# A change to a kernel

A Trainium2 kernel in raw Bass for eight cores. Each change is traced through the code before it is run; then its result is given, and at the end why.

## The inputs

From the reference program:

~~~python
kernel_name = 'mk_cond_resid_d1_seqx_r4_a0b8fd'
_drawn_inputs = setup_inputs
def setup_inputs(seed: int=0):
    np.random.seed(seed)
    _w = jnp.asarray
    def _rec_inputs():
        import jax
        import jax.numpy as jnp
        _rk = jax.random.key(seed)
        x = -0.000125 + 0.9999 * jax.random.normal(jax.random.fold_in(_rk, 1), (32, 256, 256), jnp.float32)
        _lenS = 256 - jax.random.randint(jax.random.fold_in(_rk, 7), (32,), 0, max(1, 256 // 4) + 1, jnp.int32)
        _lenS2 = 256 - jax.random.randint(jax.random.fold_in(_rk, 8), (32,), 0, max(1, 256 // 4) + 1, jnp.int32)
        cond_1024 = -0.00493535 + 1.00056 * jax.random.normal(jax.random.fold_in(_rk, 11), (32, 256), jnp.float32)
        return (x, cond_1024)
    x, cond_1024 = _rec_inputs()
    def _L0_cond_setup():
        import jax, jax.numpy as jnp
        import numpy as np
        import math
        N, T, D, H = (64, 128, 256, 256)
        key = jax.random.key(seed)
        k1, k2, k3, k4 = jax.random.split(key, 4)
        x = jax.random.normal(k1, (N, T, D), dtype=jnp.float32)
        h0 = jax.random.normal(k2, (N, H), dtype=jnp.float32)
        Wx = jax.random.normal(k3, (D, 4 * H), dtype=jnp.float32) / math.sqrt(D)
        Wh = jax.random.normal(k4, (H, 4 * H), dtype=jnp.float32) / math.sqrt(H)
        b = jnp.zeros((4 * H,), dtype=jnp.float32)
        return {'x': x, 'h0': h0, 'Wx': Wx, 'Wh': Wh, 'b': b}
    _L0_cond_all = _L0_cond_setup()
    _L0_cond_in = {k: v for k, v in _L0_cond_all.items() if k in ('Wx', 'Wh', 'b')}
    del _L0_cond_all
    return {'x': x, 'cond_1024': cond_1024, 'L0_cond_Wx': _L0_cond_in['Wx'], 'L0_cond_Wh': _L0_cond_in['Wh'], 'L0_cond_b': _L0_cond_in['b']}
def setup_inputs(seed=0):
    import zlib
    import numpy as np
    out = dict(_drawn_inputs(seed))
    spreads = {'L0_cond_b': (0.0, 0.1)}
    factors = {'cond_1024': 4.679}
    for name, (base, spread) in spreads.items():
        noise = np.random.default_rng([zlib.crc32(name.encode()), seed]).standard_normal(out[name].shape)
        drawn = base * np.exp(spread * noise) if base else spread * noise
        out[name] = jnp.asarray(drawn.astype(out[name].dtype))
    for name, factor in factors.items():
        out[name] = (out[name] * factor).astype(out[name].dtype)
    return out
~~~

## The kernel

This version passes the check below.

~~~python
from contextlib import ExitStack, contextmanager
import concourse.bass as bass
from concourse import mybir
F32 = mybir.dt.float32
F16 = mybir.dt.float16
BF16 = mybir.dt.bfloat16
F32R = mybir.dt.float32r
I32 = mybir.dt.int32
ACT = mybir.ActivationFunctionType
ALU = mybir.AluOpType
AX_X = mybir.AxisListType.X
CORES = 8
P = 128
B, T, D, H = 32, 256, 256, 256
GATES = 4
ROWS = B // CORES
SEGMENTS = 16
SEG_LEN = T // SEGMENTS
COLS = SEGMENTS * ROWS
BLOCKS = H // P
REGIONS = GATES * BLOCKS
GATE_I, GATE_F, GATE_O, GATE_G = range(GATES)
ORDER = tuple((gate, m) for m in range(BLOCKS) for gate in (GATE_I, GATE_F, GATE_G)) + ((GATE_O, 0), (GATE_O, 1))
R_IFG = (range(0, 3), range(3, 6))
R_O = range(6, 8)
PARTS = 3
HALF = SEG_LEN // 2
BANKS = 8
GATE_BANKS = 3
TILE_BANKS = BANKS - GATE_BANKS
BANK = 512
WARM_ENTRY = 8
WARM_UP = 20
BRIDGE = (3, 8)
TOP_BANK = 1
H_SCALE = 2.0 ** 14
W_TOP = 2.0 ** 14
W_LEAST = 2.0 ** -20
EXPONENT = 0x7F800000
TOLERANCE = 2.0 ** -19
DELTA_LIMIT = 2.0 ** -10 * H_SCALE
DELTA_CHUNK = 4
DELTA_CHUNKS = SEG_LEN // DELTA_CHUNK
PLAN = [(HALF, SEG_LEN), (0, 3 * SEG_LEN // 4), (0, 0), (0, 0)]
GENERAL = [(0, 0)] * SEGMENTS
COARSE_STEP, DIRECT_STEP, DELTA_STEP, GENERAL_STEP = range(4)
class Step:
    def __init__(self, t, sweep, place, kind, opens, last):
        self.t, self.sweep, self.place = t, sweep, place
        self.kind = kind
        self.coarse = kind == COARSE_STEP
        self.opens = opens
        self.last = last
        self.fresh = False
        self.h_count = 0
        self.hat_count = 0
        self.hat_needed = 0
def steps_of(plan, t0, sweep0, general):
    flat = [(n, place) for n, (first, _) in enumerate(plan) for place in range(first, SEG_LEN)]
    steps = []
    for at, (n, place) in enumerate(flat):
        kind = GENERAL_STEP if general else COARSE_STEP if place < plan[n][1] else DELTA_STEP
        if kind == DELTA_STEP and steps[-1].coarse:
            kind = DIRECT_STEP
        steps.append(Step(t0 + at, sweep0 + n, place, kind, place == plan[n][0] and sweep0 + n > 0, n == len(plan) - 1))
    for step, after in zip(steps, steps[1:]):
        step.fresh = after.kind in (COARSE_STEP, DIRECT_STEP)
    return steps
MAIN = steps_of(PLAN, 0, 0, False)
REST = steps_of(GENERAL, len(MAIN), len(PLAN), True)
LAST_SWEEP = len(PLAN) - 1
EXACT = [s for s in MAIN + REST if not s.fresh]
for number, s in enumerate(EXACT):
    s.h_count = number + 1
HATS = [s for s in MAIN if not s.fresh and s.sweep < LAST_SWEEP]
for number, s in enumerate(HATS):
    s.hat_count = number + 1
for s in MAIN:
    s.hat_needed = max([u.hat_count for u in HATS if u.place == s.place and u.sweep < s.sweep], default=0)
FULL_FROM = {next(s.t for s in MAIN if not s.coarse): REGIONS,
             next(s.t for s in MAIN if not s.coarse and s.place < HALF): 2 * REGIONS}
WLO_PIECES = 8
WLO_AT = 4
W_PIECES = 2 * BLOCKS
CUT_BY_DVE = 2
COARSE, FULL = ([(half, r, full) for half in (1, 0) for r in range(REGIONS)] for full in (False, True))
TILES = COARSE + FULL
NUMBER = [(FULL if full else COARSE).index((half, r, full)) + 1 for half, r, full in TILES]
PRODUCTS = [(tile, kind, k) for tile in range(REGIONS, len(TILES)) for kind in (("hi", "lo", "cross") if TILES[tile][2] else ("hi",))
            for k in range(BLOCKS)]
STEP_PRODUCTS = [0,0]+[4]*4+[7]*9+[6]*5+[3]
assert sum(STEP_PRODUCTS) == len(PRODUCTS)
def products_of(t):
    before = sum(STEP_PRODUCTS[:t])
    return PRODUCTS[before:before + STEP_PRODUCTS[t]] if t < len(STEP_PRODUCTS) else []
def tiles_done(t, full):
    return [tile for tile, kind, k in (products_of(t - 1) if t > 0 else [])
            if TILES[tile][2] == full and k == BLOCKS - 1 and kind == ("cross" if full else "hi")]
WHOLE, FEW, REST_OF_HALF = slice(0, HALF), slice(0, HALF // 2), slice(HALF // 2, HALF)
COPIES = {"act": [(0, WHOLE), (1, WHOLE), (4, FEW), (2, WHOLE), (5, FEW), (7, FEW), (6, REST_OF_HALF), (5, REST_OF_HALF), (3, REST_OF_HALF)],
          "dve": [(3, FEW), (6, FEW), (7, REST_OF_HALF), (4, REST_OF_HALF)]}
FIRST_PRODUCTS = [(0, tile) for tile in range(5)] + [(1, 0), (1, 1), (1, 2), (0, 5), (1, 3), (0, 6), (1, 4), (0, 7), (1, 5), (1, 6), (1, 7)]
LATER_COARSE = [tile for tile in range(REGIONS, len(TILES)) if not TILES[tile][2]]
for tile in LATER_COARSE:
    COPIES["act" if NUMBER[tile] % 2 else "dve"].append((tile, WHOLE))
COARSE_FROM = {1: (range(REGIONS), FEW), HALF // 2: (range(REGIONS), REST_OF_HALF), HALF: (LATER_COARSE, WHOLE)}
STORE_ENDS = (4, 8, 12, 14, 15, 16)
def lstm_residual(nc, x, h0, Wx, Wh, bias, eye, out):
    ctx = ExitStack()
    with ctx:
        def sb(name, shape, dt=F32):
            return ctx.enter_context(nc.sbuf_tensor(name, shape, dt))
        def sem(name):
            return ctx.enter_context(nc.semaphore(name))
        wx_raw = sb("wx_raw", [P, BLOCKS, REGIONS, P])
        wx_hi = sb("wx_hi", [P, BLOCKS, REGIONS, P], F32R)
        wx_lo = sb("wx_lo", [P, BLOCKS, REGIONS, P], F32R)
        wh_raw = sb("wh_raw", [P, BLOCKS, REGIONS, P])
        wh_hi = sb("wh_hi", [P, BLOCKS, REGIONS, P], F16)
        wh_lo = sb("wh_lo", [P, BLOCKS, REGIONS, P], F16)
        bias_sb = sb("bias_sb", [P, REGIONS])
        eye_sb = sb("eye_sb", [P, P])
        eye_scaled = sb("eye_scaled", [P, P], F32R)
        eye_coarse = sb("eye_coarse", [P, P], BF16)
        w_max_of = sb("w_max_of", [P, W_PIECES + 1])
        w_max = sb("w_max", [P, 1])
        row_pow2 = sb("row_pow2", [P, 1])
        top_pow2 = sb("top_pow2", [1, 1])
        w_pow2 = sb("w_pow2", [P, 1])
        w_inv = sb("w_inv", [P, 1])
        w_scale = sb("w_scale", [P, 1])
        w_unscale = sb("w_unscale", [P, 1])
        full_scale = sb("full_scale", [P, 1])
        un_scale = sb("un_scale", [P, 1])
        h0_sb = sb("h0_sb", [P, BLOCKS * ROWS])
        h0_scaled = sb("h0_scaled", [P, BLOCKS * ROWS])
        h0_rest = sb("h0_rest", [P, BLOCKS * ROWS])
        h0_parts = sb("h0_parts", [P, PARTS, BLOCKS * ROWS], BF16)
        x_sb = sb("x_sb", [P, SEG_LEN, BLOCKS, COLS])
        x_hi = sb("x_hi", [P, BLOCKS, SEG_LEN, COLS], F32R)
        x_lo = sb("x_lo", [P, BLOCKS, SEG_LEN, COLS], F32R)
        xw_coarse = sb("xw_coarse", [P, SEG_LEN, REGIONS, COLS], F16)
        xw_hi = sb("xw_hi", [P, SEG_LEN, REGIONS, COLS], F32R)
        xw_lo = sb("xw_lo", [P, SEG_LEN, REGIONS, COLS], F32R)
        y_sb = sb("y_sb", [P, SEG_LEN, BLOCKS, COLS])
        h_hi = sb("h_hi", [P, BLOCKS, ROWS + COLS], F16)
        h_lo = sb("h_lo", [P, BLOCKS, ROWS + COLS], F16)
        h_hat = sb("h_hat", [P, SEG_LEN, BLOCKS, ROWS + COLS], F16)
        delta = sb("delta", [P, SEG_LEN, BLOCKS, ROWS + COLS], F16)
        c = sb("c", [P, BLOCKS, ROWS + COLS])
        h_f32 = [sb(f"h_f32_{s}", [P, SEG_LEN, BLOCKS, COLS]) for s in range(2)]
        sig_if = sb("sig_if", [P, BLOCKS, 2, COLS])
        prod = sb("prod", [P, BLOCKS, 2, COLS])
        tanh_g = sb("tanh_g", [P, BLOCKS, COLS])
        sig_o = sb("sig_o", [P, BLOCKS, COLS])
        tanh_c = sb("tanh_c", [P, BLOCKS, COLS])
        c_before = sb("c_before", [P, BLOCKS, COLS])
        apart = sb("apart", [P, 2, BLOCKS, COLS - ROWS])
        delta_max = sb("delta_max", [P, DELTA_CHUNKS])
        agrees = sb("agrees", [P, 2 * BLOCKS * (COLS - ROWS) + DELTA_CHUNKS])
        below = sb("below", [P, 2, BLOCKS, COLS - ROWS])
        all_agree = sb("all_agree", [P, 1], BF16)
        ones = sb("ones", [P, BANK], BF16)
        verdict = sb("verdict", [1, 1], I32)
        table = sb("table", [1, 1])
        psum = ctx.enter_context(nc.psum_tensor("psum", [P, BANKS, BANK], F32))
        s_wx = [sem(f"wx{k}_loaded") for k in range(BLOCKS)]
        s_wh = [[sem(f"wh{k}{part}_loaded") for part in range(2)] for k in range(BLOCKS)]
        s_x = [sem(f"x{half}_loaded") for half in range(2)]
        s_bias = sem("bias_loaded")
        s_small = sem("h0_loaded")
        s_eye_in = sem("eye_loaded")
        s_ones = sem("ones_ready")
        s_zero = sem("states_zeroed")
        s_wmax = sem("w_max_ready")
        s_row = sem("row_powers_in_one_row")
        s_row_max = sem("largest_row_power_ready")
        s_all_max = sem("largest_power_in_all_rows")
        s_scale = sem("scale_steps")
        s_eye_coarse = sem("eye_coarse_ready")
        s_eye = sem("eye_scaled_ready")
        s_wxhi = {e: sem(f"wx_hi_by_{e}") for e in ("dve", "act")}
        s_wxlo = sem("wx_lo_ready")
        s_whi = {e: sem(f"wh_hi_by_{e}") for e in ("dve", "act")}
        s_wlo = sem("wh_lo_ready")
        s_h0 = sem("h0_split_steps")
        s_xhi = [[sem(f"x_hi{half}{k}_ready") for k in range(BLOCKS)] for half in range(2)]
        s_xlo = [sem(f"x_lo{half}_ready") for half in range(2)]
        s_coarse_tile = sem("coarse_projection_in_psum")
        s_coarse = {e: sem(f"xw_coarse_by_{e}") for e in COPIES}
        s_tile = sem("projection_in_psum")
        s_xwhi = sem("xw_hi_ready")
        s_xwlo = sem("xw_lo_ready")
        s_ifg = [sem(f"ifg{m}_in_psum") for m in range(BLOCKS)]
        s_o = sem("o_in_psum")
        s_tanh_g = [sem(f"tanh_g{m}_ready") for m in range(BLOCKS)]
        s_sig_if = [sem(f"sig_if{m}_ready") for m in range(BLOCKS)]
        s_sig_o = sem("sig_o_ready")
        s_tanh_c = [sem(f"tanh_c{m}_ready") for m in range(BLOCKS)]
        s_prod = [sem(f"prod{m}_ready") for m in range(BLOCKS)]
        s_c = [sem(f"c{m}_ready") for m in range(BLOCKS)]
        s_hi = [sem(f"h_or_delta{m}_ready") for m in range(BLOCKS)]
        s_hat = sem("h_hat_renewed")
        s_h = [sem(f"h_f32_{m}_ready") for m in range(BLOCKS)]
        s_lo = [sem(f"h_lo{m}_ready") for m in range(BLOCKS)]
        s_before = sem("c_before_ready")
        s_y = sem("y_ready")
        s_stored = sem("y_stored")
        s_delta_max = sem("largest_delta_ready")
        s_check = sem("comparison_steps")
        s_count = sem("agreeing_partitions_counted")
        s_verdict = sem("verdict_ready")
        block = ctx.enter_context(nc.Block())
        N_STORES = len(STORE_ENDS)
        def own(tile, m):
            return tile[:, m, ROWS:ROWS + COLS]
        def agrees_of(part):
            size = BLOCKS * (COLS - ROWS)
            return agrees[:, part * size:(part + 1) * size].rearrange("p (m c) -> p m c", m=BLOCKS)
        def gate_psum(bank):
            return psum[:, bank, 0:3 * COLS]
        def tile_psum(tile):
            bank = tile if tile < REGIONS else GATE_BANKS + tile % TILE_BANKS
            return psum[:, bank].rearrange("p (l c) -> p l c", c=COLS)
        def coarse_copied(engine, tiles, part):
            for by, copies in COPIES.items():
                counts = [n + 1 for n, (tile, piece) in enumerate(copies) if tile in tiles and piece.start < part.stop and part.start < piece.stop]
                if counts:
                    engine.wait_ge(s_coarse[by], counts[-1])
        def coarse_copy(tile, part):
            half, r, full = TILES[tile]
            return xw_coarse[:, places(half), r][:, part], tile_psum(tile)[:, part]
        def full_copied(engine, count):
            engine.wait_ge(s_xwlo, count)
        def places(half):
            return slice(half * HALF, (half + 1) * HALF)
        def gate_blocks(part):
            return slice(part * REGIONS // 2, (part + 1) * REGIONS // 2)
        opened = {}
        @contextmanager
        def general_path(engine, name):
            opened[name] = nc.cur_bb
            engine.br("main_" + name)
            with nc.body("general_" + name, valid_engines=[engine.engine]):
                yield
                engine.br("agreed_" + name)
            nc.switch_bb("main_" + name)
        def leave_if_agreed(engine, name):
            engine.wait_ge(s_verdict, 1)
            agreeing = engine.alloc_register("agreeing")
            engine.reg_load(agreeing, verdict[0:1, 0:1])
            engine.br_lt(agreeing, P, on_true="general_" + name, on_false="agreed_" + name)
            nc.switch_bb("agreed_" + name, parent=opened[name])
        @block.sync
        def _(sp):
            def store_all(y_before, stores_before):
                start = 0
                for end in STORE_ENDS:
                    sp.wait_ge(s_y, y_before + end)
                    sp.dma_start(out[:, start:end], y_sb[:, start:end]).then_inc(s_stored, 16)
                    start = end
                sp.wait_ge(s_stored, 16 * (stores_before + N_STORES))
            with general_path(sp, "sp"):
                store_all(SEG_LEN, N_STORES)
            sp.dma_start(wx_raw[:, 0], Wx[:, 0]).then_inc(s_wx[0], 16)
            sp.dma_start(x_sb[:, places(1)], x[:, places(1)]).then_inc(s_x[1], 16)
            sp.dma_start(wx_raw[:, 1], Wx[:, 1]).then_inc(s_wx[1], 16)
            sp.dma_start(bias_sb[:, :], bias).then_inc(s_bias, 16)
            sp.dma_start(eye_sb[:, :], eye).then_inc(s_eye_in, 16)
            for k in range(BLOCKS):
                for part in range(2):
                    sp.dma_start(wh_raw[:, k, gate_blocks(part)], Wh[:, k, gate_blocks(part)]).then_inc(s_wh[k][part], 16)
            sp.dma_start(h0_sb[:, :], h0).then_inc(s_small, 16)
            sp.dma_start(x_sb[:, places(0)], x[:, places(0)]).then_inc(s_x[0], 16)
            store_all(0, 0)
            leave_if_agreed(sp, "sp")
            sp.nop()
        @block.gpsimd
        def _(pool):
            def run(steps):
                for s in steps:
                    h_of = h_f32[s.sweep % 2][:, s.place]
                    if s.last:
                        pool.wait_ge(s_h[0], s.h_count)
                        pool.wait_ge(s_h[1], s.h_count)
                        nc.gpsimd.tensor_tensor(y_sb[:, s.place], h_of, x_sb[:, s.place], ALU.add).then_inc(s_y, 1)
            with general_path(pool, "pool"):
                pool.wait_ge(s_stored, 16 * N_STORES)
                run(REST)
            nc.gpsimd.memset(h_hi[:].bitcast(I32), 0).then_inc(s_zero, 1)
            nc.gpsimd.memset(h_lo[:].bitcast(I32), 0).then_inc(s_zero, 1)
            nc.gpsimd.memset(c[:], 0.0).then_inc(s_zero, 1)
            nc.gpsimd.memset(h_hat[:].bitcast(I32), 0).then_inc(s_zero, 1)
            nc.gpsimd.memset(delta[:].bitcast(I32), 0).then_inc(s_zero, 1)
            def rest_wx(k):
                pool.wait_ge(s_wxhi["dve"], k + 1)
                if k:
                    pool.wait_ge(s_wxhi["act"], 1)
                nc.gpsimd.tensor_tensor(wx_lo[:, k], wx_raw[:, k], wx_hi[:, k].bitcast(F32), ALU.subtract).then_inc(s_wxlo, 1)
            for k in range(BLOCKS):
                rest_wx(k)
            pool.wait_ge(s_x[0], 16)
            nc.gpsimd.tensor_copy(x_hi[:, 1, places(0)], x_sb[:, places(0), 1]).then_inc(s_xhi[0][1], 1)
            pool.wait_ge(s_small, 16)
            pool.wait_ge(s_scale, 5)
            nc.gpsimd.tensor_scalar(h0_scaled[:, :], h0_sb[:, :], w_unscale[:, 0:1], None, ALU.mult).then_inc(s_h0, 1)
            pool.wait_ge(s_h0, 1)
            nc.gpsimd.tensor_copy(h0_parts[:, 0], h0_scaled[:, :]).then_inc(s_h0, 1)
            pool.wait_ge(s_h0, 2)
            nc.gpsimd.tensor_tensor(h0_rest[:, :], h0_scaled[:, :], h0_parts[:, 0], ALU.subtract).then_inc(s_h0, 1)
            pool.wait_ge(s_h0, 3)
            nc.gpsimd.tensor_copy(h0_parts[:, 1], h0_rest[:, :]).then_inc(s_h0, 1)
            pool.wait_ge(s_h0, 4)
            nc.gpsimd.tensor_tensor(h0_parts[:, 2], h0_rest[:, :], h0_parts[:, 1], ALU.subtract).then_inc(s_h0, 1)
            last_opens = next(s.t for s in MAIN if s.sweep == LAST_SWEEP)
            run(MAIN[:last_opens])
            for m in range(BLOCKS):
                pool.wait_ge(s_c[m], last_opens)
                nc.gpsimd.tensor_copy(c_before[:, m], own(c, m)).then_inc(s_before, 1)
            run(MAIN[last_opens:])
            leave_if_agreed(pool, "pool")
            pool.nop()
        @block.scalar
        def _(act):
            act.wait_ge(s_ones, 1)
            nc.scalar.activation(table[:, :], ones[0:1, 0:1], ACT.Sigmoid)
            def cut_coarse(tile, part):
                r = TILES[tile][1]
                act.wait_ge(s_coarse_tile, NUMBER[tile])
                to, projection = coarse_copy(tile, part)
                nc.scalar.activation(to, projection, ACT.Identity, bias=bias_sb[:, r:r + 1]).then_inc(s_coarse["act"], 1)
            def first_gate(out, r, function):
                act.wait_ge(s_coarse_tile, r + 1)
                return nc.scalar.activation(out, tile_psum(r)[:, 0], function, bias=bias_sb[:, r:r + 1])
            def cut_tile(tile):
                half, r, full = TILES[tile]
                act.wait_ge(s_tile, NUMBER[tile])
                nc.scalar.activation(xw_hi[:, places(half), r], tile_psum(tile),
                                     ACT.Identity, bias=bias_sb[:, r:r + 1]).then_inc(s_xwhi, 1)
            unscale = act.alloc_register("unscale")
            def renew(s):
                for m in range(BLOCKS):
                    act.wait_ge(s_h[m], s.h_count)
                nc.scalar.activation(h_hat[:, s.place, :, ROWS:ROWS + COLS], h_f32[s.sweep % 2][:, s.place], ACT.Copy,
                                     scale=H_SCALE).then_inc(s_hat, 1)
            def run(steps):
                for s in steps:
                    t = s.t
                    for m in range(BLOCKS):
                        act.wait_ge(s_ifg[m], t)
                        nc.scalar.activation(sig_if[:, m].rearrange("p f c -> p (f c)"), gate_psum(m)[:, 0:2 * COLS],
                                             ACT.Sigmoid, scale=unscale).then_inc(s_sig_if[m], 1)
                        nc.scalar.activation(tanh_g[:, m], gate_psum(m)[:, 2 * COLS:3 * COLS], ACT.Tanh,
                                             scale=unscale).then_inc(s_tanh_g[m], 1)
                    act.wait_ge(s_o, t)
                    nc.scalar.activation(sig_o[:].rearrange("p m c -> p (m c)"), gate_psum(BLOCKS)[:, 0:2 * COLS],
                                         ACT.Sigmoid, scale=unscale).then_inc(s_sig_o, 1)
                    for m in range(BLOCKS):
                        act.wait_ge(s_c[m], t + 1)
                        nc.scalar.activation(tanh_c[:, m], own(c, m), ACT.Tanh).then_inc(s_tanh_c[m], 1)
                    if t > 1 and t <= len(MAIN) and MAIN[t - 1].hat_count:
                        renew(MAIN[t - 1])
                    if t == 1:
                        cut_coarse(6, REST_OF_HALF)
                        cut_coarse(5, REST_OF_HALF)
                    if t == 2:
                        cut_coarse(3, REST_OF_HALF)
                        nc.scalar.activation(eye_scaled[:, :], eye_sb[:, :], ACT.Copy, scale=full_scale[:, 0:1]).then_inc(s_eye, 1)
                    for tile in tiles_done(t, full=False):
                        if (tile, WHOLE) in COPIES["act"]:
                            cut_coarse(tile, WHOLE)
                    for tile in tiles_done(t, full=True):
                        cut_tile(tile)
            with general_path(act, "act"):
                run(REST)
            act.wait_ge(s_x[1], 16)
            nc.scalar.activation(x_hi[:, 1, places(1)], x_sb[:, places(1), 1], ACT.Copy).then_inc(s_xhi[1][1], 1)
            act.wait_ge(s_wx[1], 16)
            nc.scalar.activation(wx_hi[:, 1, gate_blocks(1)], wx_raw[:, 1, gate_blocks(1)], ACT.Copy).then_inc(s_wxhi["act"], 1)
            act.wait_ge(s_bias, 16)
            first_gate(sig_if[:, 0, 0], R_IFG[0][0], ACT.Sigmoid).then_inc(s_sig_if[0], 1)
            cut_coarse(0, WHOLE)
            first_gate(tanh_g[:, 0], R_IFG[0][2], ACT.Tanh).then_inc(s_tanh_g[0], 1)
            cut_coarse(1, WHOLE)
            first_gate(sig_if[:, 1, 0], R_IFG[1][0], ACT.Sigmoid).then_inc(s_sig_if[1], 1)
            first_gate(tanh_g[:, 1], R_IFG[1][2], ACT.Tanh).then_inc(s_tanh_g[1], 1)
            first_gate(sig_o[:, 0], R_O[0], ACT.Sigmoid)
            first_gate(sig_o[:, 1], R_O[1], ACT.Sigmoid).then_inc(s_sig_o, 1)
            cut_coarse(4, FEW)
            cut_coarse(2, WHOLE)
            for m in range(BLOCKS):
                act.wait_ge(s_c[m], 1)
                nc.scalar.activation(tanh_c[:, m], own(c, m), ACT.Tanh).then_inc(s_tanh_c[m], 1)
            cut_coarse(5, FEW)
            cut_coarse(7, FEW)
            act.wait_ge(s_scale, 3)
            nc.scalar.activation(wh_hi[:, 1, CUT_BY_DVE:], wh_raw[:, 1, CUT_BY_DVE:], ACT.Copy, scale=w_scale[:, 0:1]).then_inc(s_whi["act"], 1)
            act.wait_ge(s_scale, 6)
            act.reg_load(unscale, un_scale[0:1, 0:1].bitcast(I32))
            run(MAIN[1:])
            leave_if_agreed(act, "act")
            act.nop()
        @block.tensor
        def _(pe):
            def keep_warm(count):
                for _ in range(count):
                    nc.tensor.matmul(psum[:, 0], ones[:, 0:P], ones[:, :], start=True, stop=True, skip_group_check=True)
            def top_half(tile):
                return tile[:].bitcast(BF16).rearrange("p (n h) -> p h n", h=2)[:, 1]
            def product(to, weights, r, inputs, half, k, start=False):
                return nc.tensor.matmul(to, weights[:, k, r], inputs[:, k, places(half)], start=start, stop=False, skip_group_check=True)
            def take_bank(tile):
                before = tile - TILE_BANKS if tile >= REGIONS + TILE_BANKS else GATE_BANKS + tile % TILE_BANKS
                if TILES[before][2]:
                    full_copied(pe, NUMBER[before])
                else:
                    coarse_copied(pe, (before,), WHOLE)
            def high_product(tile, k):
                half, r, full = TILES[tile]
                pe.wait_ge(s_wxhi["dve"], k + 1)
                if k:
                    pe.wait_ge(s_wxhi["act"], 1)
                pe.wait_ge(s_xhi[half][k], 1)
                return product(tile_psum(tile), wx_hi, r, x_hi, half, k, start=(k == 0))
            def initial(tile, parts_and_weights):
                pe.wait_ge(s_h0, 2 + PARTS)
                for k in range(BLOCKS):
                    for parts, w in parts_and_weights:
                        for part in range(parts):
                            done = nc.tensor.matmul(tile_psum(tile)[:, 0, 0:ROWS], w[:, k, TILES[tile][1]],
                                                    h0_parts[:, part, k * ROWS:(k + 1) * ROWS], start=False, stop=False,
                                                    skip_group_check=True)
                return done
            def project(tile, kind, k):
                half, r, full = TILES[tile]
                if kind == "hi":
                    if k == 0:
                        take_bank(tile)
                    done = high_product(tile, k)
                elif kind == "lo":
                    pe.wait_ge(s_xlo[half], k + 1)
                    done = product(tile_psum(tile), wx_hi, r, x_lo, half, k)
                else:
                    pe.wait_ge(s_wxlo, k + 1)
                    done = product(tile_psum(tile), wx_lo, r, x_hi, half, k)
                if k == BLOCKS - 1 and kind == ("cross" if full else "hi"):
                    if half == 0 and not full:
                        done = initial(tile, ((1, wh_hi),))
                    elif half == 0:
                        pe.wait_ge(s_wlo, WLO_PIECES)
                        done = initial(tile, ((PARTS, wh_hi), (PARTS - 1, wh_lo)))
                    done.then_inc(s_tile if full else s_coarse_tile, 1)
            IFG0, IFG1, O = range(GATE_BANKS)
            def inject(s):
                parts = ((eye_coarse, xw_coarse),) if s.coarse else ((eye_scaled, xw_hi), (eye_scaled, xw_lo))
                if s.t in COARSE_FROM:
                    coarse_copied(pe, *COARSE_FROM[s.t])
                if s.t in FULL_FROM:
                    pe.wait_ge(s_eye, 1)
                    full_copied(pe, FULL_FROM[s.t])
                if s.kind == DELTA_STEP and MAIN[s.t - 1].hat_needed:
                    pe.wait_ge(s_hat, MAIN[s.t - 1].hat_needed)
                for bank, regions in enumerate((*R_IFG, R_O)):
                    pe.wait_ge(s_sig_o if regions is R_O else s_tanh_g[bank], s.t)
                    for n, (eye_part, part) in enumerate(parts):
                        nc.tensor.matmul(gate_psum(bank)[:, 0:len(regions) * COLS], eye_part[:, :],
                                         part[:, s.place, regions[0]:regions[-1] + 1].rearrange("p r c -> p (r c)"),
                                         start=(n == 0), stop=False, skip_group_check=True)
                    if s.kind == DELTA_STEP:
                        for k in range(BLOCKS):
                            for weights in (wh_hi, wh_lo):
                                gates(s, bank, k, weights, h_hat[:, (s.place - 1) % SEG_LEN])
            def gates(s, bank, k, weights, state):
                first = 0 if s.opens else ROWS
                for at, r in enumerate((*R_IFG, R_O)[bank]):
                    done = nc.tensor.matmul(gate_psum(bank)[:, at * COLS:(at + 1) * COLS], weights[:, k, r], state[:, k, first:first + COLS],
                                            start=False, stop=False, skip_group_check=True)
                return done
            def recur(s, bank, k):
                if s.kind == DELTA_STEP:
                    return gates(s, bank, k, wh_hi, delta[:, (s.place - 1) % SEG_LEN])
                done = gates(s, bank, k, wh_hi, h_hat[:, (s.place - 1) % SEG_LEN])
                return done if s.coarse else gates(s, bank, k, wh_lo, h_hat[:, (s.place - 1) % SEG_LEN])
            def run(steps):
                for s in steps:
                    t = s.t
                    pe.wait_ge(s_hi[0], t)
                    recur(s, IFG0, 0)
                    recur(s, IFG1, 0)
                    pe.wait_ge(s_hi[1], t)
                    recur(s, IFG0, 1).then_inc(s_ifg[0], 1)
                    recur(s, IFG1, 1).then_inc(s_ifg[1], 1)
                    recur(s, O, 0)
                    recur(s, O, 1).then_inc(s_o, 1)
                    if t == 1:
                        pe.wait_ge(s_tanh_g[0], t + 1)
                        keep_warm(BRIDGE[0])
                    for tile, kind, k in products_of(t):
                        project(tile, kind, k)
                    if s is not MAIN[-1]:
                        inject(MAIN[t + 1])
            def high(s, bank, k):
                gates(s, bank, k, wh_hi, h_hi)
                return gates(s, bank, k, wh_lo, h_hi)
            def low(s, bank, k):
                return gates(s, bank, k, wh_hi, h_lo)
            def run_general(steps):
                for at, s in enumerate(steps):
                    t = s.t
                    pe.wait_ge(s_hi[0], t)
                    high(s, IFG0, 0)
                    high(s, IFG1, 0)
                    pe.wait_ge(s_hi[1], t)
                    high(s, IFG0, 1)
                    high(s, IFG1, 1)
                    pe.wait_ge(s_lo[0], t - MAIN[-1].t)
                    low(s, IFG0, 0)
                    pe.wait_ge(s_lo[1], t - MAIN[-1].t)
                    low(s, IFG0, 1).then_inc(s_ifg[0], 1)
                    low(s, IFG1, 0)
                    low(s, IFG1, 1).then_inc(s_ifg[1], 1)
                    for k in range(BLOCKS):
                        high(s, O, k)
                        done = low(s, O, k)
                    done.then_inc(s_o, 1)
                    if at + 1 < len(steps):
                        inject(steps[at + 1])
            pe.wait_ge(s_ones, 1)
            keep_warm(WARM_ENTRY)
            with general_path(pe, "pe"):
                inject(REST[0])
                run_general(REST)
            keep_warm(WARM_UP)
            for k, tile in FIRST_PRODUCTS:
                done = high_product(tile, k)
                if k == BLOCKS - 1:
                    done.then_inc(s_coarse_tile, 1)
            coarse_copied(pe, (0, TOP_BANK), WHOLE)
            keep_warm(BRIDGE[0])
            pe.wait_ge(s_eye_in, 16)
            pe.wait_ge(s_wmax, W_PIECES + 3)
            nc.tensor.matmul(psum[0:1, TOP_BANK, 0:P], top_half(row_pow2)[:, 0:1], top_half(eye_sb)[:, 0:P], start=True, stop=True,
                             skip_group_check=True).then_inc(s_row, 1)
            pe.wait_ge(s_row_max, 1)
            nc.tensor.matmul(psum[:, TOP_BANK, P:P + 1], ones[0:1, 0:P], top_half(top_pow2)[:, 0:1], start=True, stop=True,
                             skip_group_check=True).then_inc(s_all_max, 1)
            keep_warm(BRIDGE[1])
            pe.wait_ge(s_eye_coarse, 1)
            inject(MAIN[1])
            pe.wait_ge(s_zero, 5)
            pe.wait_ge(s_whi["dve"], BLOCKS)
            pe.wait_ge(s_whi["act"], 1)
            run(MAIN[1:])
            pe.wait_ge(s_check, 8)
            nc.tensor.matmul(psum[0:1, 0, 0:2], all_agree[:, :], ones[:, 0:2], start=True, stop=True,
                             skip_group_check=True).then_inc(s_count, 1)
            leave_if_agreed(pe, "pe")
            pe.nop()
        @block.vector
        def _(dve):
            nc.vector.memset(ones[:, :], 1.0).then_inc(s_ones, 1)
            nc.vector.memset(w_max_of[:, W_PIECES:], W_LEAST).then_inc(s_wmax, 1)
            def copy_coarse(tile, part):
                r = TILES[tile][1]
                dve.wait_ge(s_coarse_tile, NUMBER[tile])
                to, projection = coarse_copy(tile, part)
                nc.vector.tensor_scalar(to, projection, bias_sb[:, r:r + 1], None, ALU.add).then_inc(s_coarse["dve"], 1)
            def rest_x(half, k):
                dve.wait_ge(s_xhi[half][k], 1)
                nc.vector.tensor_tensor(x_lo[:, k, places(half)], x_sb[:, places(half), k], x_hi[:, k, places(half)].bitcast(F32),
                                        ALU.subtract).then_inc(s_xlo[half], 1)
            def rest_wh(piece):
                k, part = divmod(piece, WLO_PIECES // BLOCKS)
                regions = slice(part * BLOCKS, (part + 1) * BLOCKS)
                dve.wait_ge(s_whi["dve"], BLOCKS)
                dve.wait_ge(s_whi["act"], 1)
                nc.vector.scalar_tensor_tensor(wh_lo[:, k, regions], wh_raw[:, k, regions], w_scale[:, 0:1], wh_hi[:, k, regions],
                                               ALU.mult, ALU.subtract).then_inc(s_wlo, 1)
            def rest_tile(tile):
                half, r, full = TILES[tile]
                dve.wait_ge(s_xwhi, NUMBER[tile])
                nc.vector.scalar_tensor_tensor(xw_lo[:, places(half), r], tile_psum(tile), bias_sb[:, r:r + 1],
                                               xw_hi[:, places(half), r].bitcast(F32), ALU.add, ALU.subtract).then_inc(s_xwlo, 1)
            def full_h(s, m):
                dve.wait_ge(s_tanh_c[m], s.t + 1)
                nc.vector.tensor_tensor(h_f32[s.sweep % 2][:, s.place, m], sig_o[:, m], tanh_c[:, m], ALU.mult).then_inc(s_h[m], 1)
            def fresh_h(s, m):
                dve.wait_ge(s_tanh_c[m], s.t + 1)
                nc.vector.scalar_tensor_tensor(own(h_hat[:, s.place], m), sig_o[:, m], H_SCALE, tanh_c[:, m],
                                               ALU.mult, ALU.mult).then_inc(s_hi[m], 1)
            def delta_h(s, m):
                dve.wait_ge(s_h[m], s.h_count)
                nc.vector.scalar_tensor_tensor(own(delta[:, s.place], m), h_f32[s.sweep % 2][:, s.place, m], H_SCALE,
                                               own(h_hat[:, s.place], m), ALU.mult, ALU.subtract).then_inc(s_hi[m], 1)
            def largest_delta(s):
                chunk = s.place // DELTA_CHUNK
                for m in range(BLOCKS):
                    dve.wait_ge(s_hi[m], s.t + 1)
                nc.vector.tensor_reduce(delta_max[:, chunk:chunk + 1],
                                        delta[:, chunk * DELTA_CHUNK:s.place + 1].rearrange("p l m c -> p (l m c)"),
                                        AX_X, ALU.max, apply_absolute_value=True).then_inc(s_delta_max, 1)
            def high_h(s, m):
                dve.wait_ge(s_tanh_c[m], s.t + 1)
                nc.vector.scalar_tensor_tensor(own(h_hi, m), sig_o[:, m], H_SCALE, tanh_c[:, m], ALU.mult, ALU.mult).then_inc(s_hi[m], 1)
            def low_h(s, m):
                dve.wait_ge(s_h[m], s.h_count)
                dve.wait_ge(s_hi[m], s.t + 1)
                nc.vector.scalar_tensor_tensor(own(h_lo, m), h_f32[s.sweep % 2][:, s.place, m], H_SCALE, own(h_hi, m),
                                               ALU.mult, ALU.subtract).then_inc(s_lo[m], 1)
            def run(steps):
                for s in steps:
                    t = s.t
                    state = slice(0, COLS) if s.opens else slice(ROWS, ROWS + COLS)
                    I, F = range(2)
                    def forget(m):
                        dve.wait_ge(s_sig_if[m], t + 1)
                        dve.wait_ge(s_c[m], t)
                        nc.vector.tensor_tensor(prod[:, m, F], sig_if[:, m, F], c[:, m, state], ALU.mult).then_inc(s_prod[m], 1)
                    def enter(m):
                        dve.wait_ge(s_tanh_g[m], t + 1)
                        nc.vector.tensor_tensor(prod[:, m, I], sig_if[:, m, I], tanh_g[:, m], ALU.mult).then_inc(s_prod[m], 1)
                    def next_c(m):
                        if s.sweep == LAST_SWEEP and s.opens:
                            dve.wait_ge(s_before, m + 1)
                        dve.wait_ge(s_prod[m], 2 * t)
                        nc.vector.tensor_tensor(own(c, m), prod[:, m, I], prod[:, m, F], ALU.add).then_inc(s_c[m], 1)
                    forget(0)
                    enter(0)
                    forget(1)
                    enter(1)
                    next_c(0)
                    next_c(1)
                    if s is MAIN[-1]:
                        break
                    if s.kind == GENERAL_STEP:
                        high_h(s, 0)
                        high_h(s, 1)
                        full_h(s, 0)
                        full_h(s, 1)
                        low_h(s, 0)
                        low_h(s, 1)
                        continue
                    if s.fresh:
                        fresh_h(s, 0)
                        fresh_h(s, 1)
                    else:
                        full_h(s, 0)
                        full_h(s, 1)
                        if s.hat_needed:
                            dve.wait_ge(s_hat, s.hat_needed)
                        delta_h(s, 0)
                        delta_h(s, 1)
                    if s.last and (s.place % DELTA_CHUNK == DELTA_CHUNK - 1 or s.place == SEG_LEN - 2):
                        largest_delta(s)
                    if t == 1:
                        copy_coarse(7, REST_OF_HALF)
                        dve.wait_ge(s_x[0], 16)
                        nc.vector.tensor_copy(x_hi[:, 0, places(0)], x_sb[:, places(0), 0]).then_inc(s_xhi[0][0], 1)
                    if t == 2:
                        copy_coarse(4, REST_OF_HALF)
                        rest_x(0, 0)
                    if t == 3:
                        rest_x(0, 1)
                    if WLO_AT <= t < WLO_AT + WLO_PIECES:
                        rest_wh(t - WLO_AT)
                    for tile in tiles_done(t, full=False):
                        if (tile, WHOLE) in COPIES["dve"]:
                            copy_coarse(tile, WHOLE)
                    for tile in tiles_done(t - 1, full=True):
                        rest_tile(tile)
            end = MAIN[-1]
            with general_path(dve, "dve"):
                for m in range(BLOCKS):
                    high_h(end, m)
                    low_h(end, m)
                run(REST)
            dve.wait_ge(s_wx[0], 16)
            nc.vector.tensor_copy(wx_hi[:, 0], wx_raw[:, 0]).then_inc(s_wxhi["dve"], 1)
            dve.wait_ge(s_x[1], 16)
            nc.vector.tensor_copy(x_hi[:, 0, places(1)], x_sb[:, places(1), 0]).then_inc(s_xhi[1][0], 1)
            dve.wait_ge(s_wx[1], 16)
            nc.vector.tensor_copy(wx_hi[:, 1, gate_blocks(0)], wx_raw[:, 1, gate_blocks(0)]).then_inc(s_wxhi["dve"], 1)
            def largest(k, part):
                dve.wait_ge(s_wh[k][part], 16)
                at = 2 * k + part
                nc.vector.tensor_reduce(w_max_of[:, at:at + 1], wh_raw[:, k, gate_blocks(part)].rearrange("p r n -> p (r n)"),
                                        AX_X, ALU.max, apply_absolute_value=True).then_inc(s_wmax, 1)
            def first_c(m):
                dve.wait_ge(s_sig_if[m], 1)
                dve.wait_ge(s_tanh_g[m], 1)
                nc.vector.tensor_tensor(own(c, m), sig_if[:, m, 0], tanh_g[:, m], ALU.mult).then_inc(s_c[m], 1)
            rest_x(1, 0)
            rest_x(1, 1)
            largest(0, 0)
            largest(0, 1)
            largest(1, 0)
            dve.wait_ge(s_zero, 5)
            first_c(0)
            largest(1, 1)
            dve.wait_ge(s_wmax, W_PIECES + 1)
            nc.vector.tensor_reduce(w_max[:, :], w_max_of[:, :], AX_X, ALU.max).then_inc(s_wmax, 1)
            dve.wait_ge(s_wmax, W_PIECES + 2)
            nc.vector.tensor_scalar(row_pow2[:, :].bitcast(I32), w_max[:, :].bitcast(I32), EXPONENT, None,
                                    ALU.bitwise_and).then_inc(s_wmax, 1)
            first_c(1)
            dve.wait_ge(s_row, 1)
            nc.vector.tensor_reduce(top_pow2[:, :], psum[0:1, TOP_BANK, 0:P], AX_X, ALU.max).then_inc(s_row_max, 1)
            dve.wait_ge(s_bias, 16)
            copy_coarse(3, FEW)
            dve.wait_ge(s_all_max, 1)
            nc.vector.tensor_copy(w_pow2[:, :], psum[:, TOP_BANK, P:P + 1]).then_inc(s_scale, 1)
            nc.vector.reciprocal(w_inv[:, :], psum[:, TOP_BANK, P:P + 1]).then_inc(s_scale, 1)
            dve.wait_ge(s_scale, 2)
            nc.vector.tensor_scalar(w_scale[:, :], w_inv[:, :], W_TOP, None, ALU.mult).then_inc(s_scale, 1)
            nc.vector.tensor_scalar(full_scale[:, :], w_inv[:, :], W_TOP * H_SCALE, None, ALU.mult).then_inc(s_scale, 1)
            nc.vector.tensor_scalar(w_unscale[:, :], w_pow2[:, :], 1.0 / W_TOP, None, ALU.mult).then_inc(s_scale, 1)
            nc.vector.tensor_scalar(un_scale[:, :], w_pow2[:, :], 1.0 / (W_TOP * H_SCALE), None, ALU.mult).then_inc(s_scale, 1)
            dve.wait_ge(s_eye_in, 16)
            dve.wait_ge(s_scale, 4)
            nc.vector.tensor_scalar(eye_coarse[:, :], eye_sb[:, :], full_scale[:, 0:1], None, ALU.mult).then_inc(s_eye_coarse, 1)
            nc.vector.tensor_scalar(wh_hi[:, 0], wh_raw[:, 0], w_scale[:, 0:1], None, ALU.mult).then_inc(s_whi["dve"], 1)
            nc.vector.tensor_scalar(wh_hi[:, 1, :CUT_BY_DVE], wh_raw[:, 1, :CUT_BY_DVE], w_scale[:, 0:1], None,
                                    ALU.mult).then_inc(s_whi["dve"], 1)
            dve.wait_ge(s_sig_o, 1)
            copy_coarse(6, FEW)
            fresh_h(MAIN[0], 0)
            fresh_h(MAIN[0], 1)
            run(MAIN[1:])
            kept = slice(0, COLS - ROWS)
            for m in range(BLOCKS):
                dve.wait_ge(s_c[m], end.t + 1)
            nc.vector.tensor_tensor(apart[:, 0], c[:, :, ROWS:COLS], c_before[:, :, kept], ALU.subtract).then_inc(s_check, 1)
            dve.wait_ge(s_check, 1)
            nc.vector.tensor_scalar(below[:, 0], apart[:, 0], TOLERANCE, None, ALU.is_le).then_inc(s_check, 1)
            full_h(end, 0)
            full_h(end, 1)
            dve.wait_ge(s_check, 2)
            nc.vector.scalar_tensor_tensor(agrees_of(0), apart[:, 0], -TOLERANCE, below[:, 0], ALU.is_ge, ALU.mult).then_inc(s_check, 1)
            dve.wait_ge(s_delta_max, DELTA_CHUNKS)
            nc.vector.tensor_scalar(agrees[:, -DELTA_CHUNKS:], delta_max[:, :], DELTA_LIMIT, None, ALU.is_le).then_inc(s_check, 1)
            for m in range(BLOCKS):
                dve.wait_ge(s_h[m], end.h_count)
            nc.vector.tensor_tensor(apart[:, 1], h_f32[end.sweep % 2][:, end.place, :, kept],
                                    h_f32[1 - end.sweep % 2][:, end.place, :, kept], ALU.subtract).then_inc(s_check, 1)
            dve.wait_ge(s_check, 5)
            nc.vector.tensor_scalar(below[:, 1], apart[:, 1], TOLERANCE, None, ALU.is_le).then_inc(s_check, 1)
            dve.wait_ge(s_check, 6)
            nc.vector.scalar_tensor_tensor(agrees_of(1), apart[:, 1], -TOLERANCE, below[:, 1], ALU.is_ge, ALU.mult).then_inc(s_check, 1)
            dve.wait_ge(s_check, 7)
            nc.vector.tensor_reduce(all_agree[:, :], agrees[:, :], AX_X, ALU.min).then_inc(s_check, 1)
            dve.wait_ge(s_count, 1)
            nc.vector.tensor_copy(verdict[:, :], psum[0:1, 0, 0:1]).then_inc(s_verdict, 1)
            leave_if_agreed(dve, "dve")
            dve.nop()
def core_program(nc, shapes):
    names = {n: nc.dram_tensor(n, shape, F32, kind="ExternalInput").ap() for n, shape in shapes.items()}
    y = nc.dram_tensor("y", [P, SEG_LEN, BLOCKS, COLS], F32, kind="ExternalOutput").ap()
    lstm_residual(nc, names["x"], names["h0"], names["Wx"], names["Wh"], names["bias"], names["eye"], y)
def kernel(x, cond_1024, L0_cond_Wx, L0_cond_Wh, L0_cond_b):
    import numpy as np
    import concourse.bacc as bacc
    from concourse.bass_utils import run_bass_kernel_spmd
    g, m = (list(v) for v in zip(*ORDER))
    def weights(w):
        w = np.asarray(w).reshape(BLOCKS, P, GATES, BLOCKS, P)[:, :, g, m]
        return np.ascontiguousarray(w.transpose(1, 0, 2, 3))
    x = np.asarray(x)
    h0 = np.asarray(cond_1024)
    wx, wh = weights(L0_cond_Wx), weights(L0_cond_Wh)
    bias = np.ascontiguousarray(np.asarray(L0_cond_b).reshape(GATES, BLOCKS, P)[g, m].T)
    eye = np.eye(P, dtype=np.float32)
    in_maps = []
    for core in range(CORES):
        rows = slice(core * ROWS, (core + 1) * ROWS)
        xc = x[rows].reshape(ROWS, SEGMENTS, SEG_LEN, BLOCKS, P).transpose(4, 2, 3, 1, 0).reshape(P, SEG_LEN, BLOCKS, COLS)
        hc = h0[rows].reshape(ROWS, BLOCKS, P).transpose(2, 1, 0).reshape(P, BLOCKS * ROWS)
        in_maps.append({"x": np.ascontiguousarray(xc), "h0": np.ascontiguousarray(hc),
                        "Wx": wx, "Wh": wh, "bias": bias, "eye": eye})
    nc = bacc.Bacc("TRN2", target_bir_lowering=False, num_devices=1)
    core_program(nc, {name: a.shape for name, a in in_maps[0].items()})
    res = run_bass_kernel_spmd(nc, in_maps, core_ids=list(range(CORES)))
    y = np.empty(x.shape, dtype=np.float32)
    for core in range(CORES):
        yc = res.results[core]["y"].reshape(P, SEG_LEN, BLOCKS, SEGMENTS, ROWS)
        y[core * ROWS:(core + 1) * ROWS] = yc.transpose(4, 3, 1, 2, 0).reshape(ROWS, T, D)
    return y
~~~

## The check

Each version is built for the chip and then run in the instruction-level simulator with its race detector on. The run must end, and the outputs must be finite and agree with the reference within bounds. A version can fail by a data race, a semaphore race, a deadlock, NaN or inf, wrong values, a read of memory that it has not written, or a refusal by the build. The simulator fills memory that was never written with NaN and refuses most reads of bytes that still belong to an earlier tile. The race detector takes semaphore waits and drains, with what follows from them, as order. Queue order serves between TensorE's matmuls and transposes, except in the row-tile case below; on another engine it does not order a compute instruction's write after an earlier compute instruction's read, whatever the distance. It also counts as data races, when nothing orders them, two engines on one PSUM bank and 32-partition quadrant, reads included; two matmuls from different row tiles of one tiling mode into one bank and quadrant; and two Pool instructions in which different Q7 cores both read or both write the same 16 partitions, the cores being counted from each operand's start partition. A wait on an engine's compute instruction covers its earlier compute instructions. Most reads of SBUF or PSUM bytes last written under another tensor's name are refused, padding included.

## Change 1, to the kernel above

~~~diff
--- before.py
+++ after.py
@@ -38,7 +38,7 @@
 W_LEAST = 2.0 ** -20
 EXPONENT = 0x7F800000
 TOLERANCE = 2.0 ** -19
-DELTA_LIMIT = 2.0 ** -10 * H_SCALE
+DELTA_LIMIT = 2.0
 DELTA_CHUNK = 4
 DELTA_CHUNKS = SEG_LEN // DELTA_CHUNK
 PLAN = [(HALF, SEG_LEN), (0, 3 * SEG_LEN // 4), (0, 0), (0, 0)]
~~~

### Trace

1. One hunk, one line: `DELTA_LIMIT` changes from `2.0 ** -10 * H_SCALE` = 16 to 2.0. It is read once, in the `ALU.is_le` over `delta_max` that fills the last four columns of `agrees`. No buffer, shape or semaphore is edited; the operand stays an fp32 immediate.

2. Can `delta_max` stay at or below 2? `delta_h` forms `h_f32 * 2**14 - h_hat`. In sweep 3, `h_hat` was renewed from sweep 2 as fp16 of `h * 2**14`. For |h| in 0.5 to 1 the scaled value lies in 8192..16384, where fp16 spacing is 8 and rounding error reaches 4. For 0.25 to 0.5 the spacing is 4 and the error reaches 2. Even perfectly converged sweeps leave deltas up to 4.

3. Are there such h? Gates have pre-activations near unit spread, h is `sig_o * tanh_c`, and each core has 128 x 2 x 64 x 15 values in the last sweep. Values above 0.5 occur in large numbers and about half have error above 2. Hence some partitions get 0 from the `ALU.min`, `verdict` is below 128, and `br_lt(agreeing, P)` goes to the general blocks. The old limit 16 left room above this rounding floor.

4. Plan numbers: MAIN has 8+16+16+16 = 56 steps, t = 0..55. `EXACT` starts at t=20, so the end has `h_count` 36. REST has 256 steps, t = 56..311, sweeps 4..19.

5. Do the general waits meet their counts? DVE runs `high_h(end, m)`: `s_hi` goes 55 to 56; `low_h(end, m)` needs `s_h` 36, given by `full_h(end, ...)`, and makes `s_lo` 1. PE at t=56 needs `s_hi` 56, `s_lo` 56-55 = 1, and in `inject` needs `s_tanh_g` and `s_sig_o` 56, all reached at MAIN t=55. ACT needs `s_ifg` 56, supplied by PE. `forget` needs `s_c` 56, and `next_c` needs `s_prod` 112. A middle trip, t=100, needs `s_lo` 45, and REST[43] made it 45. Last trip t=311 needs `s_lo` 256, made by REST[254]. No deadlock appears.

6. Bank 0: the count matmul and the DVE copy to `verdict` precede PE's `wait_ge(s_verdict, 1)`, so `inject(REST[0])` is ordered. Its `start=True` over all partitions clears the bits in every quadrant, as the Trainium skill's PSUM page says. `h_hi` and `h_lo` rewriting follows `s_tanh_c`, which ACT issues after `s_o`, PE's last matmul of the step. This closes.

7. Output storage: Pool's general block waits `s_stored` 96 before rewriting `y_sb`, and SP then expects `s_y` 16+end and `s_stored` 192. Six stores each time give those counts.

8. Who rewrites what Pool reads? In MAIN sweep 3, Pool executes `tensor_tensor(y_sb[...], h_of, x_sb[...])` with `h_of = h_f32[3 % 2]`, thus `h_f32_1`, for places 0..15. Its increment is `s_y`. In REST, sweep 4 writes `h_f32_0`; sweep 5, from t=72, has `full_h` write `h_f32_1` at place 0, then on to place 15 at t=87.

9. Is that write after the Pool read? `s_y` is awaited only by SP; `s_stored` only by SP and Pool. DVE's later waits are on `s_tanh_c`, `s_c`, `s_sig_if`, `s_hi` and so on, and its last Pool semaphore is `s_before`, whose increments precede all sweep 3 adds. ACT and PE wait on nothing that Pool does after that point either, and `s_check`, `s_count` and `s_verdict` come from DVE and PE. No chain runs from Pool's adds to `full_h` of sweep 5. The architecture page of the Trainium skill says the engines run in parallel and synchronise only through semaphores. The distance of many steps is time, not order.

10. The same hazard for ACT's `renew` of `h_f32_0` closes: DVE waits on later ACT instructions before sweep 4. DVE's own comparison reads close through the `s_check` waits.

11. Ranking: arithmetic in the general path looks sound (sixteen sweeps carry exact state through sixteen segments), and the counts match. The formerly skipped path exposes an unordered write of `h_f32_1` against Pool's main read on every schedule. The forecast is a data race.

Verdict before the run: it fails with a data race (chance of passing: 30 in 100).

### Result

The version failed with a data race.

~~~text
RaceCondition: Single-core race (core 0)
WRITE(h_f32_1) without proper synchronization with prior op READ(h_f32_1) which is Pool instruction #21, but this WRITE is only synchronized with Pool instructions through #20.
Prior Instruction I-177 :  PL TensorTensor wait:S[h_f32_1_ready]>=21 out=[dt.float32@y_sb_set:[[2048, 128], [1, 128]]] in=[dt.float32@h_f32_1_set:[[2048, 128], [1, 128]], dt.float32@x_sb_set:[[2048, 128], [1, 128]]] op=AluOpType.add  update:S[y_ready]++1
Current Instruction I-23368 : DVE TensorTensor wait:S[tanh_c0_ready]>=73 out=[dt.float32@h_f32_1_set:[[2048, 128], [1, 64]]] in=[dt.float32@sig_o_set:[[128, 128], [1, 64]], dt.float32@tanh_c_set:[[128, 128], [1, 64]]] op=AluOpType.mult  update:S[h_f32_0_ready]++1
~~~

## Trying a fix

Step 9 found this. Pool instruction #21 waits `s_h[1]` for 21, the `h_count` of t=40, place 0; the DVE write waits `s_tanh_c[0]` for 73, so t=72, place 0. DVE needs Pool's main adds counted before `run(REST)`; `s_y` 16 supplies that for every place.

~~~diff
--- before.py
+++ after.py
@@ -674,4 +674,5 @@
                     high_h(end, m)
                     low_h(end, m)
+                dve.wait_ge(s_y, SEG_LEN)
                 run(REST)
             dve.wait_ge(s_wx[0], 16)
~~~

Sixteen main adds bring `s_y` to 16, and their last input comes from `full_h(end, ...)`, before the new wait, so it cannot deadlock. Pool's later increments follow `s_stored` 96, which follows the counted sixteen. The wait orders all sweep 3 reads before REST's writes. The remaining risk is a later hazard or wrong value in the general sweeps, whose waits otherwise appear complete. Chance of passing: 90 in 100.

The patched version passed the check.

The run passed, on input that the earlier message shows entering REST, so its counts and values met the check; the patched version was not run on a chip. The patch cures the fault and keeps the limit of 2.0. It gives up overlap of REST's sweep 4, which writes `h_f32_0`, with Pool's last MAIN adds. Waiting before the first `full_h` of sweep 5 would be late enough.

## Why change 1 failed

The deciding rule is the checker's: semaphore waits give order between engines, and distance in steps gives none. The Trainium skill's architecture page likewise says that engines synchronise only through semaphores. Before the change the limit of 16 kept this input out of the general path, where the same lines were already unordered. The accesses are 32 steps apart, so actual harm on a chip is unclear.

The trace in hindsight. The forecast before the change was run was right. Steps 8 and 9 decided it, and both hold. The message settles that this input leaves the agreed path, which steps 2 and 3 argued from fp16 rounding and an estimate of h; it does not name the comparison that failed. The version before the change passed without entering REST, and only `DELTA_LIMIT` differs, so it was the comparison of `delta_max`. The patched version ran to its end with no second fault, which bears out the absence of deadlock in step 5 and the sound arithmetic of step 11 for this input.

To carry over. When a change can send an input into a fallback path that it did not enter before, trace that fallback as newly live code and check that each buffer it rewrites is ordered after every earlier reader in the main path.
